# A change to a kernel

A Trainium2 kernel in raw Bass. Each change is traced through the code before it is run; then its result is given, and at the end why.

## The inputs

The reference program's inputs, by name, type and shape:

~~~text
x: float32 [8, 512, 512]
ctx_1024: float32 [8, 512, 512]
L0_attn_W_attn: float32 [512, 1536]
L0_attn_b_attn: float32 [1536]
L0_attn_W_proj: float32 [512, 512]
L0_attn_b_proj: float32 [512]
L0_attn_q_gamma: float32 [32]
L0_attn_q_beta: float32 [32]
L0_attn_k_gamma: float32 [32]
L0_attn_k_beta: float32 [32]
L0_xattn_Wq: float32 [512, 512]
L0_xattn_bq: float32 [512]
L0_xattn_Wk: float32 [512, 512]
L0_xattn_bk: float32 [512]
L0_xattn_Wv: float32 [512, 512]
L0_xattn_bv: float32 [512]
L0_xattn_Wo: float32 [512, 512]
L0_xattn_bo: float32 [512]
L0_ffn_w_gate: float32 [2048, 512]
L0_ffn_w_up: float32 [2048, 512]
L0_ffn_w_down: float32 [512, 2048]
~~~

## The kernel

This version passes the check below. Parts that the changes do not touch are left out, as marked.

~~~python
from contextlib import ExitStack
import numpy as np
import concourse.bass as bass
from concourse import mybir
F32 = mybir.dt.float32
F32R = mybir.dt.float32r
BF16 = mybir.dt.bfloat16
FP8 = mybir.dt.float8e4
ALU = mybir.AluOpType
ACT = mybir.ActivationFunctionType
AXX = mybir.AxisListType.X
P = 128
NB, S, D = 8, 512, 512
H, HD = 16, 32
F = 2048
NT = S // P
NC = D // P
HG = P // HD
NG = H // HG
NF = F // 512
KF = F // P
ROUNDS = 4
SLOTS = NG * NT
SCALE = float(HD) ** -0.5
EPS = 1e-5
MAGIC = 1.5 * 2.0 ** 23
MASKED = -1e30
RING = 3
REPLACED = -3e38
LO, HI = -1, NB + 2
SIGNALS = ["shared_full", "shared_read", "score_full", "score_read", "turned_full", "turned_read",
# ... lines 32 to 36 left out
class Stages:
    def __init__(self, i):
        def on(b):
            return 0 <= b < NB
        self.self_now, self.self_next, self.self_last = on(i), on(i + 1), on(i - 1)
        self.proj1 = on(i - 1)
        self.cross_now, self.cross_next, self.cross_last = on(i - 2), on(i - 1), on(i - 3)
        self.mlp = on(i - 3)
    def key(self):
        return (self.self_now, self.self_next, self.self_last, self.proj1, self.cross_now, self.cross_next,
                self.cross_last, self.mlp)
def feeds(st, s):
    order = [(src, t) for src in ("x", "x1", "ctx") for t in range(NT)]
    slots = [10, 10, 10, 11, 11, 11, 12, 12, 12, 13, 13, 13]
    return [(k, src, t) for k, (src, t) in enumerate(order) if slots[k] == s
            and (st.self_next if src == "x" else st.cross_next)]
def all_feeds(st):
    return [f for s in range(SLOTS) for f in feeds(st, s)]
def self_group(st, s):
    g = s // NT + 1
    return g if (st.self_next if g == NG else st.self_now) else None
def cross_group(st, s):
    g = s // NT + 1
    return g if (st.cross_next if g == NG else st.cross_now) else None
def mlp_chunk(st, s, early):
    t, r = (s - 4) // 3, (s - 4) % 3
    return [(t, 2 * r + (not early))] if st.mlp and s >= 4 and t < NT and r < 2 else []
def mlp_down(st, s):
    return [(s - 6) // 3] if st.mlp and s >= 6 and (s - 6) % 3 == 0 else []
def early_units(st, s):
    u = []
    if st.mlp and s < NT:
        u += [("cross_oT", s), ("cross_out", s)]
    if st.proj1 and s < NT:
        u += [("self_oT", s), ("self_out", s)]
    if st.mlp and 1 <= s <= NT:
        u.append(("x2T", s - 1))
    for t, n in mlp_chunk(st, s, True):
        u += [("gate", t, n), ("up", t, n)]
    if s % NT == 3 and cross_group(st, s):
        u += [("cross_k", cross_group(st, s), t) for t in range(NT)] + [("cross_q", s + 1)]
    return u
def late_units(st, s):
    u = []
    if (s + 2) % NT and (st.cross_now if s + 2 < SLOTS else st.cross_next):
        u.append(("cross_q", s + 2))
    if (s + 1) % NT and st.self_now:
        u.append(("self_q", s + 1))
    u += [("feed", *f) for f in feeds(st, s)]
    for t in mlp_down(st, s):
        u += [("hT", t, q) for q in range(NF)]
    for t, n in mlp_chunk(st, s, False):
        u += [("gate", t, n), ("up", t, n)]
    g = self_group(st, s)
    if g:
        u += [("self_qkv", g, t) for t in ((0, 1, 2, 3), (), (), ())[s % NT]]
    for t in mlp_down(st, s):
        u.append(("down", t))
    g = cross_group(st, s)
    if g:
        u += [("cross_qkv", g, t) for t in ((), (0, 1), (2, 3), ())[s % NT]]
    g = self_group(st, s)
    if s % NT == 3 and g:
        u += [("self_k", g, t) for t in range(NT)] + [("self_q", s + 1)]
    return u
def shared_units(st, s):
    return early_units(st, s) + late_units(st, s)
ACT_READS = {"cross_oT": 1, "self_oT": 1, "hT": 1, "x2T": 1, "gate": 2, "up": 1, "self_qkv": 3, "cross_qkv": 2,
             "self_k": 1, "cross_k": 1, "self_q": 1, "cross_q": 1, "feed": 1}
STACKED = {"self_q", "self_k", "cross_q", "cross_k"}
STAGES = 3
ROUND_ORDER = [("max", j) for j in range(HG)] + [("replace", j) for j in range(HG)]
LAST_ORDER = [("max", 0)] + [step for j in range(1, HG) for step in (("max", j), ("replace", j - 1))] + [("replace", HG - 1)]
class Counts:
    def __init__(self, st):
        self.order, self.given = {}, {}
# ... lines 113 to 115 left out
        self.apply_self, self.apply_cross = apply_self, apply_cross
        self.bank, self.before = {}, {}
        held = [None, None]
        n = 0
        self.oT_before, out = {}, None
        self.stacked = [u for s in range(SLOTS) for u in shared_units(st, s) if u[0] in STACKED]
        for s in range(SLOTS):
            for u in shared_units(st, s):
                if u[0].endswith("_oT"):
                    self.oT_before[u] = out
                elif u[0].endswith("_out"):
                    out = u
                self.bank[u], self.before[u] = n % 2, held[n % 2]
                held[n % 2] = u
                n += 1
# ... lines 131 to 168 left out
    def _add(self, name, label):
        self.order.setdefault(name, {})[label] = len(self.order.get(name, {})) + 1
    def two_before(self, name, label):
        return max(0, self.order[name][label] - 2)
    def plan(self, name, label):
        self._add(name, label)
    def upto(self, name, label, each=1):
        return each * self.order.get(name, {}).get(label, 0)
    def step(self, name, label, each=1):
        self.given[name] = self.given.get(name, 0) + 1
        assert self.order[name][label] == self.given[name], (name, label)
        return each
    def end(self):
        for name, labels in self.order.items():
            assert self.given.get(name, 0) == len(labels), (name, self.given.get(name, 0), len(labels))
def decoder_layer(nc, x, ctx_in, W_attn, b_attn, W_proj, b_proj, q_gamma, q_beta, k_gamma, k_beta,
# ... lines 185 to 188 left out
    wa_dram = nc.dram_tensor("wa_by_group", (NG, P, NC, 3, P), F32, kind="Internal").ap()
    wc_dram = nc.dram_tensor("wc_by_group", (NG, P, NC, 3, P), F32, kind="Internal").ap()
    x1_rows = nc.dram_tensor("x1_rows", (NB * S, D), F32, kind="Internal").ap()
    x2_rows = nc.dram_tensor("x2_rows", (NB * S, D), F32, kind="Internal").ap()
    with ExitStack() as keep:
        def sb(name, shape, dt=F32, stack=keep):
            return stack.enter_context(nc.sbuf_tensor(name, shape, dt))
        def sem(name, stack=keep):
            return stack.enter_context(nc.semaphore(name))
        banks = [keep.enter_context(nc.psum_tensor(f"bank{k}", [P, 512], F32)) for k in range(8)]
# ... lines 199 to 220 left out
        w_group = sb("w_group", [P, NC, 3 * P])
        feed = [sb(f"feed{k}", [P, D]) for k in range(RING)]
        xT = sb("xT", [P, NC, S])
        x1T = sb("x1T", [P, NC, S])
# ... lines 225 to 247 left out
        oT = sb("oT", [P, NC, P])
        xres, x1res = feed[0], feed[1]
        x2T = sb("x2T", [P, NT, NC, P], BF16)
        mstat = sb("mstat", [P, 6])
        mv, mcol = sb("mv", [P, 2]), sb("mcol", [P, 8])
        gate_scale, up_amax = sb("gate_scale", [P, NT, 2]), sb("up_amax", [P, NT])
        th, uc = sb("th", [P, 512]), sb("uc", [P, 512])
        x2t, x2h = th, uc
        hh = sb("hh", [P, NF, 512])
        hmx, hcol = sb("hmx", [P, NF]), sb("hcol", [P, 4])
        hT = sb("hT", [P, KF, P], BF16)
        x2res = sb("x2res", [P, D])
        fstat, fmv, fcol = sb("fstat", [P, 6]), sb("fmv", [P, 2]), sb("fcol", [P, 4])
        sems = {n: sem(n) for n in SIGNALS}
        nums = [s.num for s in sems.values()]
        assert max(nums) - min(nums) == len(nums) - 1
        with nc.Block() as block:
            @block.vector
            def _(dve):
                for v in (*sv, *cv):
                    dve.memset(v[:, :, :, HD:HD + 1], 1.0)
        def one_iteration(i, st):
            C = Counts(st)
            upto, step = C.upto, C.step
            (shared_full, shared_read, score_full, score_read, turned_full, turned_read, smax, sexp, sbias, cbias,
             cexp, topk, so_full, so_recip, so_norm, crest, cprob, co_full,
             co_recip, co_norm, sq_done, rstd_done, shat_done, sumsq_done, dve_rows, pool_rows, feed_stats, feed_pool,
             h_dve, h_pool, rmax_done, w_in) = (sems[n] for n in SIGNALS[:32])
            head_affine, stage_high, stage_low = (sems[n] for n in ("head_affine", "stage_high", "stage_low"))
            feed_in = [sems[f"feed_in{k}"] for k in range(RING)]
            xres_in, x1res_in, x1_out, x2_out, x2res_in, y_out = (sems[n] for n in (
                "xres_in", "x1res_in", "x1_out", "x2_out", "x2res_in", "y_out"))
            def rows(ap, b, t):
                return ap[bass.ds(b * S + t * P, P), :]
            fs = all_feeds(st)
            ring = {f: n for n, f in enumerate(fs)}
            normed = [f for f in fs if f[1] != "ctx"]
            for f in fs:
                C.plan(f"feed_in{ring[f] % RING}", f)
            for f in normed:
                for k in range(2):
                    C.plan("feed_stats", (f, k))
                for k in range(5):
                    C.plan("feed_pool", (f, k))
            was = [g for g in range(1, NG + 2) if (st.self_next if g >= NG else st.self_now)]
            wcs = [g for g in range(1, NG + 2) if (st.cross_next if g >= NG else st.cross_now)]
            uses = sorted([(4 * (g - 1) - 1, "self", g) for g in was] + [(4 * (g - 1) + 1, "cross", g) for g in wcs if g <= NG])
            loads = [(max(0, at), which, g, (uses[k - 1][1] + "_qkv", uses[k - 1][2], NT - 1) if k else None)
                     for k, (at, which, g) in enumerate(uses) if (which, g) != ("self", 1)]
            for _, which, g, _ in loads:
                C.plan("w_in", (which, g))
            for g in was:
                if g <= NG:
                    C.plan("sq_done", g)
                    C.plan("sumsq_done", g)
                    C.plan("rstd_done", (g, 0))
# ... lines 304 to 348 left out
            def freed(eng, u):
                b = C.before[u]
                if b is None:
                    return
                if b[0] in ACT_READS:
                    eng.wait_ge(shared_read, upto("shared_read", (b, ACT_READS[b[0]] - 1)))
                elif b[0] == "cross_out":
                    eng.wait_ge(dve_rows, upto("dve_rows", ("x2", b[1])))
                elif b[0] == "self_out":
                    eng.wait_ge(dve_rows, upto("dve_rows", ("x1", b[1])))
                else:
                    eng.wait_ge(h_dve, upto("h_dve", ("out", b[1])))
            def source(u):
                kind, t = u[0], (u[2] if u[0].endswith("_k") else u[1] % NT)
                x_ = {"self_k": sx[:, t, 1, :], "cross_k": cqk[:, t, P:2 * P], "cross_q": cqk[:, t, 0:P],
                      "self_q": sx[:, t, 2 * (u[1] // NT % 2), :]}[kind]
                return x_.rearrange("p (h d) -> p h d", d=HD).unsqueeze(2).to_broadcast([P, HG, 2, HD])
            def parts_of(u, low):
                buf = stage[C.stacked.index(u) % STAGES]
                return buf[:, :, 2 * low:2 * low + 2, :] if u[0].endswith("_q") else buf[:, :, low::2, :]
            def four(ap):
                return ap.rearrange("p (c n) -> p c n", c=4)
            with nc.Block() as block:
                @block.sync
                def _(sp):
                    def load_weights(which, g, before):
                        if before:
                            sp.wait_ge(shared_full, upto("shared_full", before))
                        sp.dma_start(w_group[:].rearrange("p c (k n) -> p c k n", k=3),
                                     (wa_dram if which == "self" else wc_dram)[g % NG]).then_inc(
                                         w_in, step("w_in", (which, g), 16))
                    def load_feed(f):
                        k, src, t = f
                        n = ring[f]
                        if n >= RING:
                            sp.wait_ge(shared_full, upto("shared_full", ("feed", *fs[n - RING])))
                        if st.proj1:
                            sp.wait_ge(x1_out, upto("x1_out", NT - 1, 16))
                        a, b = {"x": (x_rows, i + 1), "x1": (x1_rows, i - 1), "ctx": (ctx_rows, i - 1)}[src]
                        sp.dma_start(feed[n % RING][:], rows(a, b, t)).then_inc(feed_in[n % RING], step(f"feed_in{n % RING}", f, 16))
                    pending = list(fs)
                    for s in range(SLOTS):
# ... lines 391 to 427 left out
                    if st.self_next:
                        sp.wait_ge(w_in, upto("w_in", ("self", NG + 1), 16))
                @block.tensor
                def _(pe):
                    def free(name, read, label):
                        if C.two_before(name, label):
                            pe.wait_ge(read, C.two_before(name, label))
                    def probs_self(m, j):
                        qt = m % NT
                        pe.wait_ge(sexp, upto("sexp", (m, j)))
                        free("turned_read", turned_read, ("self", m, j))
                        for k in range(qt + 1):
                            mm = pe.transpose(turned_ps[j % 2][:, k * P:(k + 1) * P], sP[j][:, k * P:(k + 1) * P], ident[:])
                        mm.then_inc(turned_full, step("turned_full", ("self", m, j)))
                    def values_self(m, j):
                        qt, g = m % NT, (m // NT) % NG
                        pe.wait_ge(turned_read, upto("turned_read", ("self", m, j)))
                        if j == 0 and m - 1 in C.apply_self:
                            pe.wait_ge(so_norm, upto("so_norm", m - 1))
                        for k in range(qt + 1):
                            mm = pe.matmul(so_ps[:, j * (HD + 1):(j + 1) * (HD + 1)], sPT[j % 2][:, k * P:(k + 1) * P],
                                           sv[g % 2][:, k, j, :], start=k == 0, stop=k == qt)
                        if j == HG - 1:
                            mm.then_inc(so_full, step("so_full", m))
                    def scores_self(s, j):
                        qt = s % NT
                        free("score_read", score_read, ("self", s, j))
                        if s and not j:
                            pe.wait_ge(shared_read, upto("shared_read", (("self_q", s), 0)))
                        pe.matmul(score_ps[j % 2][:, 0:(qt + 1) * P], sq_stack[:, j, :], sk_stack[:, j, 0:(qt + 1) * P],
                                  start=True, stop=False)
                        pe.matmul(score_ps[j % 2][:, qt * P:(qt + 1) * P], ident16[:], mask16[:], start=False,
                                  stop=True).then_inc(score_full, step("score_full", ("self", s, j)))
                    def probs_cross(m, j):
                        pe.wait_ge(cprob, upto("cprob", (m, j)))
                        free("turned_read", turned_read, ("cross", m, j))
                        for k in range(NT):
                            mm = pe.transpose(turned_ps[j % 2][:, k * P:(k + 1) * P], cS[m % 2][j][:, k * P:(k + 1) * P], ident[:])
                        mm.then_inc(turned_full, step("turned_full", ("cross", m, j)))
                    def values_cross(m, j):
                        g = (m // NT) % NG
                        pe.wait_ge(turned_read, upto("turned_read", ("cross", m, j)))
                        if j == 0 and m - 1 in C.apply_cross:
                            pe.wait_ge(co_norm, upto("co_norm", m - 1))
                        for k in range(NT):
                            mm = pe.matmul(co_ps[:, j * (HD + 1):(j + 1) * (HD + 1)], cPT[j % 2][:, k * P:(k + 1) * P],
                                           cv[g % 2][:, k, j, :], start=k == 0, stop=k == NT - 1)
                        if j == HG - 1:
                            mm.then_inc(co_full, step("co_full", m))
                    def scores_cross(n, j):
                        free("score_read", score_read, ("cross", n, j))
                        if not j:
                            pe.wait_ge(shared_read, upto("shared_read", (("cross_q", n), 0)))
                        pe.matmul(score_ps[j % 2][:], cq_stack[:, j, :], ck_stack[:, j, :], start=True,
                                  stop=True).then_inc(score_full, step("score_full", ("cross", n, j)))
                    def turn(ps, src):
                        for c in range(4):
                            mm = pe.transpose(ps[:, c * P:(c + 1) * P], src(c), ident[:])
                        return mm
                    def unit(u, s):
                        ps = shared_ps[C.bank[u]]
                        freed(pe, u)
# ... lines 490 to 520 left out
                        elif kind == "self_qkv":
                            g, t = u[1], u[2]
                            if t == 0:
                                pe.wait_ge(w_in, upto("w_in", ("self", g), 16))
                                if g == NG:
                                    pe.wait_ge(shared_read, upto("shared_read", (("feed", 3, "x", 3), 0)))
                            for part in range(3):
                                at = part * D + (g % NG) * P
# ... lines 529 to 533 left out
                        elif kind == "cross_qkv":
                            g, t = u[1], u[2]
                            if t == 0:
                                pe.wait_ge(w_in, upto("w_in", ("cross", g), 16))
                                if g == NG:
                                    pe.wait_ge(shared_read, upto("shared_read", (("feed", 11, "ctx", 3), 0)))
                            at = (g % NG) * 3 * P
                            pe.matmul(ps[:, 0:3 * P], ones16[32:35, :], bias16[32:35, at:at + 3 * P], start=True, stop=False)
                            for c in range(NC):
# ... lines 543 to 552 left out
                        else:
                            f = u[1:]
                            n = ring[f]
                            if f[1] == "ctx":
                                pe.wait_ge(feed_in[n % RING], upto(f"feed_in{n % RING}", f, 16))
                            else:
                                pe.wait_ge(feed_pool, upto("feed_pool", (f, 4)))
                            mm = turn(ps, lambda c: feed[n % RING][:, c * P:(c + 1) * P])
                        mm.then_inc(shared_full, step("shared_full", u))
                    for s in range(SLOTS):
# ... lines 563 to 569 left out
                        if s - 1 in C.apply_self:
                            values_self(s - 1, HG - 1)
                        for u in early_units(st, s):
                            unit(u, s)
                        for j in range(HG):
                            if s - 1 in C.apply_cross:
                                probs_cross(s - 1, j)
                            if st.cross_now if s < SLOTS - 1 else st.cross_next:
                                scores_cross(s + 1, j)
                            if s - 1 in C.apply_cross and j:
                                values_cross(s - 1, j - 1)
                        if s - 1 in C.apply_cross:
                            values_cross(s - 1, HG - 1)
                        for u in late_units(st, s):
                            unit(u, s)
                @block.scalar
                def _(act):
                    def unit(u):
                        ps = shared_ps[C.bank[u]]
                        kind = u[0]
                        act.wait_ge(shared_full, upto("shared_full", u))
                        def read(k, *a, **kw):
                            return act.activation(*a, **kw).then_inc(shared_read, step("shared_read", (u, k)))
                        if kind in ("cross_oT", "self_oT"):
                            act.wait_ge(shared_full, upto("shared_full", C.oT_before[u]))
                            read(0, oT[:], four(ps[:]), ACT.Copy)
                        elif kind == "x2T":
                            read(0, x2T[:, u[1], :, :], four(ps[:]), ACT.Copy, bias=-MAGIC)
                        elif kind == "gate":
                            if (u[1], u[2]) != (0, 0):
                                prev = (u[1], u[2] - 1) if u[2] else (u[1] - 1, NF - 1)
                                act.wait_ge(h_pool, upto("h_pool", ("r", *prev)))
                            else:
                                act.wait_ge(x2_out, upto("x2_out", NT - 1, 16))
                            if u[2] == 0:
                                act.wait_ge(pool_rows, upto("pool_rows", ("quant", u[1], 1)))
                            read(0, th[:], ps[:], ACT.Tanh, scale=gate_scale[:, u[1], 0:1])
                            if u[1]:
                                act.wait_ge(shared_full, upto("shared_full", ("hT", u[1] - 1, u[2])))
                            read(1, hh[:, u[2], :], ps[:], ACT.Copy, scale=gate_scale[:, u[1], 1:2])
                        elif kind == "up":
                            if (u[1], u[2]) != (0, 0):
                                prev = (u[1], u[2] - 1) if u[2] else (u[1] - 1, NF - 1)
                                act.wait_ge(h_dve, upto("h_dve", ("h", *prev)))
                            read(0, uc[:], ps[:], ACT.Copy)
                        elif kind == "hT":
                            if u[1] and not u[2]:
                                act.wait_ge(shared_full, upto("shared_full", ("down", u[1] - 1)))
                            read(0, hT[:, 4 * u[2]:4 * u[2] + 4, :], four(ps[:]), ACT.Copy, bias=-MAGIC)
                        elif kind in ("self_qkv", "cross_qkv"):
                            g, t = u[1], u[2]
                            if kind == "cross_qkv":
                                if t == 0:
                                    act.wait_ge(stage_low, upto("stage_low", ("cross_q", NT * g - 1)))
                                read(0, cqk[:, t, :], ps[:, 0:2 * P], ACT.Copy)
                                v = cv
                            else:
                                if t == 0:
                                    act.wait_ge(stage_low, max(upto("stage_low", ("self_k", g - 1, NT - 1)),
                                                               upto("stage_low", ("self_q", NT * (g - 1) - 1))))
                                read(0, sx[:, t, 2 * (g % 2), :], ps[:, 0:P], ACT.Copy)
                                read(1, sx[:, t, 1, :], ps[:, P:2 * P], ACT.Copy)
                                v = sv
                            if t == 0 and g >= 2:
                                full, name = (so_full, "so_full") if kind == "self_qkv" else (co_full, "co_full")
                                act.wait_ge(full, upto(name, 4 * (g - 1) - 1))
                            read(ACT_READS[kind] - 1, v[g % 2][:, t, :, 0:HD], ps[:, 2 * P:3 * P].rearrange("p (h d) -> p h d", h=HG), ACT.Copy)
                        elif kind in ("self_k", "cross_k"):
                            read(0, (sk_stack if kind == "self_k" else ck_stack)[:, :, u[2] * P:(u[2] + 1) * P], four(ps[:]), ACT.Copy)
                        elif kind in ("self_q", "cross_q"):
                            read(0, (sq_stack if kind == "self_q" else cq_stack)[:], four(ps[:]), ACT.Copy)
                        elif kind == "feed":
                            dst = {"x": xT, "x1": x1T, "ctx": ctxT}[u[2]]
                            read(0, dst[:, :, u[3] * P:(u[3] + 1) * P], four(ps[:]), ACT.Copy)
                    def high_part(n):
                        u = C.stacked[n]
                        if n >= STAGES:
                            act.wait_ge(shared_full, upto("shared_full", C.stacked[n - STAGES]))
                        if u[0] in ("self_q", "self_k"):
                            act.wait_ge(head_affine, upto("head_affine", (u[1] if u[0] == "self_k" else u[1] // NT, 3)))
                        elif u[0] == "cross_k":
                            act.wait_ge(shared_read, upto("shared_read", (("cross_qkv", u[1], u[2]), 0)))
                        act.activation(parts_of(u, 0), source(u), ACT.Copy).then_inc(stage_high, step("stage_high", u))
                    def staged(units):
                        mine = [C.stacked.index(u) for u in units if u[0] in STACKED]
                        return mine[:STAGES], {C.stacked[n - STAGES]: n for n in mine[STAGES:]}
                    for s in range(SLOTS):
                        m = s - 1
                        for j in range(HG):
# ... lines 659 to 667 left out
                            if st.self_now:
                                n = (s % NT + 1) * P
                                act.wait_ge(score_full, upto("score_full", ("self", s, j)))
                                act.activation(sP[j][:, 0:n], score_ps[j % 2][:, 0:n], ACT.Copy).then_inc(
                                    score_read, step("score_read", ("self", s, j)))
                        before, after = staged(early_units(st, s))
                        for n in before:
                            high_part(n)
                        for u in early_units(st, s):
                            if u[0] in ACT_READS:
                                unit(u)
                            if u in after:
                                high_part(after[u])
                        for j in range(HG):
                            if m in C.apply_cross:
                                act.wait_ge(turned_full, upto("turned_full", ("cross", m, j)))
                                act.activation(cPT[j % 2][:], turned_ps[j % 2][:], ACT.Copy).then_inc(
                                    turned_read, step("turned_read", ("cross", m, j)))
                            if st.cross_now if s < SLOTS - 1 else st.cross_next:
                                act.wait_ge(score_full, upto("score_full", ("cross", s + 1, j)))
                                act.activation(cS[(s + 1) % 2][j][:], score_ps[j % 2][:], ACT.Copy).then_inc(
                                    score_read, step("score_read", ("cross", s + 1, j)))
                            if st.cross_now:
                                act.wait_ge(cbias, upto("cbias", s))
                                act.wait_ge(topk, upto("topk", (s, 0, "replace", j)))
                                act.activation(cS[s % 2][j][:], cS[s % 2][j][:], ACT.Exp, bias=cnb[s % 2][:, j:j + 1],
                                               scale=SCALE).then_inc(cexp, step("cexp", (s, j)))
                            if st.self_now:
                                n = (s % NT + 1) * P
                                act.wait_ge(sbias, upto("sbias", s))
                                act.activation(sP[j][:, 0:n], sP[j][:, 0:n], ACT.Exp, bias=snb[:, j:j + 1],
                                               scale=SCALE).then_inc(sexp, step("sexp", (s, j)))
                            if j == 1:
                                before, after = staged(late_units(st, s))
                                for n in before:
                                    high_part(n)
                        for u in late_units(st, s):
                            if u[0] in ACT_READS:
                                unit(u)
                            if u in after:
                                high_part(after[u])
                @block.vector
                def _(dve):
                    def top_step(s, r, half, j):
                        src = cS[s % 2][j] if r == 0 else cW[j]
                        if half == "max":
                            if r == 0:
                                dve.wait_ge(score_read, upto("score_read", ("cross", s, j)))
                                if s:
                                    dve.wait_ge(cbias, upto("cbias", s - 1))
# ... lines 718 to 728 left out
                    def top_half(s, r, half):
                        if st.cross_now:
                            for j in range(HG):
                                top_step(s, r, half, j)
                    def row_maxima(s):
                        if st.cross_now:
                            dve.wait_ge(topk, upto("topk", (s, 0, "max", HG - 1)))
                            dve.wait_ge(cbias, upto("cbias", s - 1))
                            dve.tensor_copy(rowmax[:], top8[:, :, 0]).then_inc(rmax_done, step("rmax", s))
                    def norm(m, ps, full, recip, done, r_t, o_t, name):
                        qt, g = m % NT, (m // NT) % NG
                        dve.wait_ge(full, upto(name + "_full", m))
                        o = ps[:, 0:HG * (HD + 1)].rearrange("p (h d) -> p h d", h=HG)
                        dve.wait_ge(done, upto(name + "_norm", m - 1))
                        dve.reciprocal(r_t[:], o[:, :, HD]).then_inc(recip, step(name + "_recip", m))
                        dve.wait_ge(recip, upto(name + "_recip", m))
                        if m >= 0 and g == 0:
                            dve.wait_ge(shared_full, upto("shared_full", (("cross_oT" if name == "co" else "self_oT"), qt)))
                        dve.tensor_tensor(o_t[:, qt, g * P:(g + 1) * P].rearrange("p (h d) -> p h d", h=HG), o[:, :, 0:HD],
                                          r_t[:].unsqueeze(2).to_broadcast([P, HG, HD]), ALU.mult).then_inc(
                                              done, step(name + "_norm", m))
                    def cross_rows(s):
# ... lines 751 to 761 left out
                        dve.wait_ge(dve_rows, upto("dve_rows", ("stats", s)))
                        dve.bn_aggr(mv[:], mstat[:]).then_inc(dve_rows, step("dve_rows", ("aggr", s)))
                    def self_rows(s):
                        if s >= NT or not st.proj1:
                            return
                        dve.wait_ge(shared_full, upto("shared_full", ("self_out", s)))
                        dve.wait_ge(xres_in, upto("xres_in", s, 16))
                        dve.tensor_tensor(xres[:], shared_ps[C.bank[("self_out", s)]][:], xres[:], ALU.add).then_inc(
                            dve_rows, step("dve_rows", ("x1", s)))
# ... lines 771 to 802 left out
                    def down(s):
                        for t in mlp_down(st, s):
                            dve.wait_ge(shared_full, upto("shared_full", ("down", t)))
                            dve.wait_ge(x2res_in, upto("x2res_in", t, 16))
                            dve.wait_ge(h_pool, upto("h_pool", ("scale", t)))
                            dve.scalar_tensor_tensor(x2res[:], shared_ps[C.bank[("down", t)]][:], hcol[:, 3:4], x2res[:],
                                                     ALU.mult, ALU.add).then_inc(h_dve, step("h_dve", ("out", t)))
                    def feed_stats_of(s):
                        for f in feeds(st, s):
                            if f[1] == "ctx":
                                continue
                            n, p = ring[f], normed.index(f)
                            dve.wait_ge(feed_in[n % RING], upto(f"feed_in{n % RING}", f, 16))
                            if p:
                                dve.wait_ge(feed_stats, upto("feed_stats", (normed[p - 1], 1)))
                            dve.bn_stats(fstat[:], feed[n % RING][:]).then_inc(feed_stats, step("feed_stats", (f, 0)))
                            dve.wait_ge(feed_stats, upto("feed_stats", (f, 0)))
                            if p:
                                dve.wait_ge(feed_pool, upto("feed_pool", (normed[p - 1], 4)))
                            dve.bn_aggr(fmv[:], fstat[:]).then_inc(feed_stats, step("feed_stats", (f, 1)))
                    def sum_squares(s):
                        g = self_group(st, s)
                        if s % NT == 1 and g:
                            dve.wait_ge(sq_done, upto("sq_done", g))
                            dve.wait_ge(shat_done, upto("shat_done", g - 1))
                            dve.tensor_reduce(srs[:], ssq[:].rearrange("p t k (h d) -> p (t k h) d", d=HD), AXX, ALU.add).then_inc(
                                sumsq_done, step("sumsq_done", g))
                    def norm_cross(m):
                        if m in C.apply_cross:
                            norm(m, co_ps, co_full, co_recip, co_norm, co_r, co, "co")
# ... lines 833 to 865 left out
                def _(pool):
                    def layer_norm(src, dst, mvt, col, name, sem_, label, ready):
                        ready()
                        pool.tensor_scalar(col[:, 0:1], mvt[:, 1:2], 1.0, EPS, ALU.mult, ALU.add).then_inc(sem_, step(name, label(0)))
                        pool.wait_ge(sem_, upto(name, label(0)))
                        pool.tensor_tensor(col[:, 1:2], col[:, 0:1], minus_half[:, 0:1], ALU.pow).then_inc(sem_, step(name, label(1)))
                        pool.wait_ge(sem_, upto(name, label(1)))
                        pool.tensor_tensor(col[:, 2:3], mvt[:, 0:1], col[:, 1:2], ALU.mult).then_inc(sem_, step(name, label(2)))
                        pool.wait_ge(sem_, upto(name, label(2)))
                        pool.tensor_scalar(col[:, 3:4], col[:, 2:3], -1.0, 0.0, ALU.mult, ALU.add).then_inc(sem_, step(name, label(3)))
                        pool.wait_ge(sem_, upto(name, label(3)))
                        return pool.tensor_scalar(dst, src, col[:, 1:2], col[:, 3:4], ALU.mult, ALU.add)
                    def rows_ln(s):
                        if s >= NT or not st.mlp:
                            return
                        def ready():
                            pool.wait_ge(dve_rows, upto("dve_rows", ("aggr", s)))
                            if s:
                                pool.wait_ge(shared_full, upto("shared_full", ("x2T", s - 1)))
                                pool.wait_ge(pool_rows, upto("pool_rows", ("quant", s - 1, 2)))
                        layer_norm(x2t[:], x2h[:], mv, mcol, "pool_rows", pool_rows, lambda k: ("ln", s, k), ready).then_inc(
                            pool_rows, step("pool_rows", ("ln", s, 4)))
                        pool.wait_ge(pool_rows, upto("pool_rows", ("ln", s, 4)))
# ... lines 889 to 902 left out
                    def silu(s, early):
                        for t, n in mlp_chunk(st, s, early):
                            pool.wait_ge(shared_read, upto("shared_read", (("gate", t, n), 1)))
                            pool.tensor_scalar(th[:], th[:], 1.0, 1.0, ALU.add, ALU.mult).then_inc(h_pool, step("h_pool", ("t1", t, n)))
                            pool.wait_ge(h_pool, upto("h_pool", ("t1", t, n)))
                            pool.tensor_tensor(hh[:, n, :], th[:], hh[:, n, :], ALU.mult).then_inc(
                                h_pool, step("h_pool", ("r", t, n)))
                    def inner_quant(s):
                        for t, n in mlp_chunk(st, s, False):
                            if n == NF - 1:
                                pool.wait_ge(h_dve, upto("h_dve", ("inv", t)))
                                if t:
                                    pool.wait_ge(h_dve, upto("h_dve", ("out", t - 1)))
                                pool.tensor_tensor(hcol[:, 3:4], hcol[:, 1:2], wscale[:, 2:3], ALU.mult).then_inc(
                                    h_pool, step("h_pool", ("scale", t)))
                                for q in range(NF):
                                    pool.tensor_scalar(hh[:, q, :], hh[:, q, :], hcol[:, 2:3], MAGIC, ALU.mult, ALU.add).then_inc(
                                        h_pool, step("h_pool", ("q", t, q)))
                    def squares(s):
                        g = self_group(st, s)
                        if s % NT == 1 and g:
                            pool.wait_ge(shared_read, upto("shared_read", (("self_qkv", g, NT - 1), 1)))
                            pool.wait_ge(sumsq_done, upto("sumsq_done", g - 1))
                            x_ = sx[:, :, g % 2:g % 2 + 2, :]
                            pool.tensor_tensor(ssq[:], x_, x_, ALU.mult).then_inc(sq_done, step("sq_done", g))
# ... lines 928 to 941 left out
                    def affine(s):
                        g = self_group(st, s)
                        if s % NT == 2 and g:
                            for k in range(4):
                                part = k // 2
                                pool.wait_ge(*((head_affine, upto("head_affine", (g, k - 1))) if k % 2 else
                                               (shat_done, upto("shat_done", g))))
                                for_all = gb[:, k, :].unsqueeze(1).to_broadcast([P, HG * NT, HD])
                                x_ = sx[:, :, 1 if part else 2 * (g % 2), :].rearrange("p t (h d) -> p t h d", d=HD)
                                pool.tensor_tensor(x_, x_, for_all.rearrange("p (t h) d -> p t h d", h=HG),
                                                   ALU.add if k % 2 else ALU.mult).then_inc(
                                    head_affine, step("head_affine", (g, k)))
                    def low_parts(units):
                        for u in units:
                            if u[0] in STACKED:
                                pool.wait_ge(stage_high, upto("stage_high", u))
                                pool.tensor_tensor(parts_of(u, 1), source(u), parts_of(u, 0).bitcast(F32), ALU.subtract).then_inc(
                                    stage_low, step("stage_low", u))
                    for s in range(SLOTS):
# ... lines 961 to 971 left out
                                pool.wait_ge(crest, upto("crest", (s - 2, HG - 1)))
                            pool.tensor_scalar(cnb[s % 2][:], rowmax[:], -SCALE, 0.0, ALU.mult, ALU.add).then_inc(
                                cbias, step("cbias", s))
                        if st.self_now:
                            pool.wait_ge(smax, upto("smax", (s, HG - 1)))
                            if s:
                                pool.wait_ge(sexp, upto("sexp", (s - 1, HG - 1)))
                            pool.tensor_scalar(snb[:], smx[:], -SCALE, 0.0, ALU.mult, ALU.add).then_inc(sbias, step("sbias", s))
                        low_parts(early_units(st, s))
                        inner_quant(m)
                        squares(s)
                        affine(s)
                        silu(s, True)
                        head_norm(s)
                        rows_ln(s)
                        for f in feeds(st, s):
                            if f[1] == "ctx":
                                continue
                            n, p = ring[f], normed.index(f)
                            def ready():
                                pool.wait_ge(feed_stats, upto("feed_stats", (f, 1)))
                                if p:
                                    pool.wait_ge(feed_pool, upto("feed_pool", (normed[p - 1], 4)))
                            layer_norm(feed[n % RING][:], feed[n % RING][:], fmv, fcol, "feed_pool", feed_pool, lambda k: (f, k),
                                       ready).then_inc(feed_pool, step("feed_pool", (f, 4)))
                        low_parts(late_units(st, s))
            C.end()
        def iteration(i, st):
            one_iteration(i, st)
            nc.gpsimd.sem_clear(range(min(nums), max(nums) + 1))
            nc.all_engine_barrier()
        steady = [i for i in range(LO, HI + 1) if Stages(i).key() == Stages(3).key()]
        for i in range(LO, steady[0]):
# ... lines 1005 to 1009 left out
def setup(nc, T):
# ... lines 1011 to 1014 left out
    with ExitStack() as tmp:
        def sb(name, shape, dt=F32):
            return tmp.enter_context(nc.sbuf_tensor(name, shape, dt))
        def sem(name):
            return tmp.enter_context(nc.semaphore(name))
# ... lines 1020 to 1030 left out
        NBIAS = 4 + 3 * NG
        with nc.Block() as block:
            @block.sync
            def _(sp):
# ... lines 1035 to 1060 left out
                for g in range(NG):
                    for part in range(3):
                        sp.dma_start(wc_dram[g, :, :, part, :],
                                     wcT[:, :, part, g * P:(g + 1) * P]).then_inc(s_out, 16)
                sp.wait_ge(s_out, 2 * 3 * NG * 16)
                sp.wait_ge(s_res, 5 * 16)
            @block.gpsimd
# ... lines 1068 to 1082 left out
            def _(dve):
                dve.wait_ge(s_w, 16)
                for c in range(NC):
                    dve.tensor_reduce(hmean[:, c, :], wnat[:, c, 0:2 * D].rearrange("p (h d) -> p h d", d=HD),
                                      AXX, ALU.add).then_inc(s_mean, 1)
                dve.wait_ge(s_b, 16 * (1 + 3 * NG + 2))
                dve.tensor_reduce(hmean[0:1, NC, :], brow[:, 0:2 * D].rearrange("p (h d) -> p h d", d=HD),
                                  AXX, ALU.add).then_inc(s_mean, 1)
# ... lines 1091 to 1112 left out
            def _(pe):
                pe.wait_ge(s_const, 3)
                for k in range(4):
                    pe.wait_ge(s_x[k % 2], 16 * (k // 2 + 1))
                    for o in range(NC):
                        n = k * NC + o
                        if n >= 2:
                            pe.wait_ge(s_xa, n - 1)
                        for c in range(NC):
                            mm = pe.transpose(banks[n % 2][:, c * P:(c + 1) * P], wx[k % 2][:, o, c * P:(c + 1) * P], ident[:])
                        mm.then_inc(s_xp, 1)
            @block.scalar
            def _(act):
                for k in range(4):
                    for o in range(NC):
                        n = k * NC + o
                        act.wait_ge(s_xp, n + 1)
                        dst = woT[:, :, o * P:(o + 1) * P] if k == 3 else wcT[:, :, k, o * P:(o + 1) * P]
                        act.activation(dst, banks[n % 2][:].rearrange("p (c n) -> p c n", c=NC), ACT.Copy).then_inc(s_xa, 1)
    with ExitStack() as tmp:
        def sem(name):
            return tmp.enter_context(nc.semaphore(name))
        natural = [tmp.enter_context(nc.sbuf_tensor(f"wnat{k}", [P, 16, 512], F32)) for k in range(3)]
        scratch = tmp.enter_context(nc.sbuf_tensor("scratch", [P, F], BF16))
        ones32 = tmp.enter_context(nc.sbuf_tensor("ones32b", [P, P], F32))
        sums = tmp.enter_context(nc.sbuf_tensor("sums", [P, 3, 4], F32))
        sum3 = tmp.enter_context(nc.sbuf_tensor("sum3", [P, 3], F32))
        winv = tmp.enter_context(nc.sbuf_tensor("winv", [P, 3], F32))
# ... lines 1141 to 1144 left out
            def _(sp):
                for k, w in enumerate((T["w_gate"], T["w_up"])):
                    sp.dma_start(natural[k][:], w.rearrange("(o p) n -> p o n", p=P)).then_inc(s_in[k], 16)
                sp.dma_start(natural[2][:].rearrange("p (a q) n -> p a (q n)", a=4),
                             T["w_down"].rearrange("(a p) n -> p a n", p=P)).then_inc(s_in[2], 16)
            @block.gpsimd
            def _(pool):
                pool.memset(ones32[:], 1.0).then_inc(s_one, 1)
# ... lines 1153 to 1185 left out
            def _(pe):
                pe.wait_ge(s_one, 1)
                pe.wait_ge(s_sum, 1)
                pe.matmul(banks[7][:, 0:3], ones32[:], sum3[:], start=True, stop=True).then_inc(s_p, 1)
                for n in range(48):
                    k, u = n // 16, n % 16
                    if n >= 4:
                        pe.wait_ge(s_a, n - 3)
                    pe.wait_ge(s_q, 2 * n + 2)
                    for b in range(4):
                        mm = pe.transpose(banks[n % 4][:, b * P:(b + 1) * P], natural[k][:, u, b * P:(b + 1) * P], ident[:])
                    mm.then_inc(s_p, 1)
NAMES = ["x", "ctx_1024", "L0_attn_W_attn", "L0_attn_b_attn", "L0_attn_W_proj", "L0_attn_b_proj",
# ... lines 1199 to 1201 left out
def kernel(**inputs):
# ... lines 1203 to 1206 left out
    for name in NAMES:
        a = np.ascontiguousarray(inputs[name])
        arrays[f"in_{name}"] = a
        args.append(nc.dram_tensor(f"in_{name}", a.shape, mybir.dt.from_np(a.dtype), kind="ExternalInput").ap())
    out = nc.dram_tensor("out_y", (NB, S, D), F32, kind="ExternalOutput").ap()
# ... lines 1212 to 1215 left out
~~~

## The check

Each version is built for the chip and then run in the instruction-level simulator with its race detector on. The run must end, and the outputs must be finite and agree with the reference within bounds. A version can fail by a data race, a semaphore race, a deadlock, NaN or inf, wrong values, a read of memory that it has not written, or a refusal by the build. The simulator fills memory that was never written with NaN and refuses most reads of bytes that still belong to an earlier tile.

## Change 1, to the kernel above

~~~diff
--- before.py
+++ after.py
@@ -76,31 +76,37 @@
     if s % NT == 3 and cross_group(st, s):
         u += [("cross_k", cross_group(st, s), t) for t in range(NT)] + [("cross_q", s + 1)]
     return u
+def mid_units(st, s):
+    u = []
+    if (s + 1) % NT and st.self_now:
+        u.append(("self_q", s + 1))
+    g = self_group(st, s)
+    if g:
+        u += [[("self_qkv", g, t) for t in range(NT - 1)], [("self_qkv", g, NT - 1)], [],
+              [("self_k", g, t) for t in range(NT)]][s % NT]
+    g = cross_group(st, s)
+    if g:
+        u += [("cross_qkv", g, t) for t in ((), (), range(NT), ())[s % NT]]
+    return u
+def mid_chunk(st, s, j):
+    u = mid_units(st, s)
+    return [u[k] for k in range(len(u)) if k * HG // len(u) == j]
 def late_units(st, s):
     u = []
     if (s + 2) % NT and (st.cross_now if s + 2 < SLOTS else st.cross_next):
         u.append(("cross_q", s + 2))
-    if (s + 1) % NT and st.self_now:
-        u.append(("self_q", s + 1))
     u += [("feed", *f) for f in feeds(st, s)]
     for t in mlp_down(st, s):
         u += [("hT", t, q) for q in range(NF)]
     for t, n in mlp_chunk(st, s, False):
         u += [("gate", t, n), ("up", t, n)]
-    g = self_group(st, s)
-    if g:
-        u += [("self_qkv", g, t) for t in ((0, 1, 2, 3), (), (), ())[s % NT]]
     for t in mlp_down(st, s):
         u.append(("down", t))
-    g = cross_group(st, s)
-    if g:
-        u += [("cross_qkv", g, t) for t in ((), (0, 1), (2, 3), ())[s % NT]]
-    g = self_group(st, s)
-    if s % NT == 3 and g:
-        u += [("self_k", g, t) for t in range(NT)] + [("self_q", s + 1)]
+    if s % NT == 3 and self_group(st, s):
+        u.append(("self_q", s + 1))
     return u
 def shared_units(st, s):
-    return early_units(st, s) + late_units(st, s)
+    return early_units(st, s) + mid_units(st, s) + late_units(st, s)
 ACT_READS = {"cross_oT": 1, "self_oT": 1, "hT": 1, "x2T": 1, "gate": 2, "up": 1, "self_qkv": 3, "cross_qkv": 2,
              "self_k": 1, "cross_k": 1, "self_q": 1, "cross_q": 1, "feed": 1}
 STACKED = {"self_q", "self_k", "cross_q", "cross_k"}
@@ -257,7 +263,8 @@
         hmx, hcol = sb("hmx", [P, NF]), sb("hcol", [P, 4])
         hT = sb("hT", [P, KF, P], BF16)
         x2res = sb("x2res", [P, D])
-        fstat, fmv, fcol = sb("fstat", [P, 6]), sb("fmv", [P, 2]), sb("fcol", [P, 4])
+        fstat = sb("fstat", [P, 6])
+        fmv, fcol = [sb(f"fmv{k}", [P, 2]) for k in range(RING)], [sb(f"fcol{k}", [P, 4]) for k in range(RING)]
         sems = {n: sem(n) for n in SIGNALS}
         nums = [s.num for s in sems.values()]
         assert max(nums) - min(nums) == len(nums) - 1
@@ -291,7 +298,7 @@
                     C.plan("feed_pool", (f, k))
             was = [g for g in range(1, NG + 2) if (st.self_next if g >= NG else st.self_now)]
             wcs = [g for g in range(1, NG + 2) if (st.cross_next if g >= NG else st.cross_now)]
-            uses = sorted([(4 * (g - 1) - 1, "self", g) for g in was] + [(4 * (g - 1) + 1, "cross", g) for g in wcs if g <= NG])
+            uses = sorted([(4 * (g - 1) - 1, "self", g) for g in was] + [(4 * (g - 1) + 2, "cross", g) for g in wcs if g <= NG])
             loads = [(max(0, at), which, g, (uses[k - 1][1] + "_qkv", uses[k - 1][2], NT - 1) if k else None)
                      for k, (at, which, g) in enumerate(uses) if (which, g) != ("self", 1)]
             for _, which, g, _ in loads:
@@ -576,6 +583,8 @@
                                 probs_cross(s - 1, j)
                             if st.cross_now if s < SLOTS - 1 else st.cross_next:
                                 scores_cross(s + 1, j)
+                            for u in mid_chunk(st, s, j):
+                                unit(u, s)
                             if s - 1 in C.apply_cross and j:
                                 values_cross(s - 1, j - 1)
                         if s - 1 in C.apply_cross:
@@ -678,6 +687,9 @@
                                 unit(u)
                             if u in after:
                                 high_part(after[u])
+                        before, after = staged(mid_units(st, s))
+                        for n in before:
+                            high_part(n)
                         for j in range(HG):
                             if m in C.apply_cross:
                                 act.wait_ge(turned_full, upto("turned_full", ("cross", m, j)))
@@ -697,10 +709,13 @@
                                 act.wait_ge(sbias, upto("sbias", s))
                                 act.activation(sP[j][:, 0:n], sP[j][:, 0:n], ACT.Exp, bias=snb[:, j:j + 1],
                                                scale=SCALE).then_inc(sexp, step("sexp", (s, j)))
-                            if j == 1:
-                                before, after = staged(late_units(st, s))
-                                for n in before:
-                                    high_part(n)
+                            for u in mid_chunk(st, s, j):
+                                unit(u)
+                                if u in after:
+                                    high_part(after[u])
+                        before, after = staged(late_units(st, s))
+                        for n in before:
+                            high_part(n)
                         for u in late_units(st, s):
                             if u[0] in ACT_READS:
                                 unit(u)
@@ -817,9 +832,9 @@
                                 dve.wait_ge(feed_stats, upto("feed_stats", (normed[p - 1], 1)))
                             dve.bn_stats(fstat[:], feed[n % RING][:]).then_inc(feed_stats, step("feed_stats", (f, 0)))
                             dve.wait_ge(feed_stats, upto("feed_stats", (f, 0)))
-                            if p:
-                                dve.wait_ge(feed_pool, upto("feed_pool", (normed[p - 1], 4)))
-                            dve.bn_aggr(fmv[:], fstat[:]).then_inc(feed_stats, step("feed_stats", (f, 1)))
+                            if p >= RING:
+                                dve.wait_ge(feed_pool, upto("feed_pool", (normed[p - RING], 4)))
+                            dve.bn_aggr(fmv[p % RING][:], fstat[:]).then_inc(feed_stats, step("feed_stats", (f, 1)))
                     def sum_squares(s):
                         g = self_group(st, s)
                         if s % NT == 1 and g:
@@ -978,6 +993,7 @@
                                 pool.wait_ge(sexp, upto("sexp", (s - 1, HG - 1)))
                             pool.tensor_scalar(snb[:], smx[:], -SCALE, 0.0, ALU.mult, ALU.add).then_inc(sbias, step("sbias", s))
                         low_parts(early_units(st, s))
+                        low_parts(mid_units(st, s))
                         inner_quant(m)
                         squares(s)
                         affine(s)
@@ -990,9 +1006,9 @@
                             n, p = ring[f], normed.index(f)
                             def ready():
                                 pool.wait_ge(feed_stats, upto("feed_stats", (f, 1)))
-                                if p:
-                                    pool.wait_ge(feed_pool, upto("feed_pool", (normed[p - 1], 4)))
-                            layer_norm(feed[n % RING][:], feed[n % RING][:], fmv, fcol, "feed_pool", feed_pool, lambda k: (f, k),
+                                if p >= RING:
+                                    pool.wait_ge(feed_pool, upto("feed_pool", (normed[p - RING], 4)))
+                            layer_norm(feed[n % RING][:], feed[n % RING][:], fmv[p % RING], fcol[p % RING], "feed_pool", feed_pool, lambda k: (f, k),
                                        ready).then_inc(feed_pool, step("feed_pool", (f, 4)))
                         low_parts(late_units(st, s))
             C.end()
~~~

### Trace

1. The diff, hunk by hunk.
   - `mid_units`/`mid_chunk` are new. `self_q(s+1)`, `self_qkv`, `cross_qkv` and `self_k` move there from `late_units`. `self_q(s+1)` for s%4==3 stays late.
   - `shared_units` becomes early + mid + late, which alters the bank alternation and `C.stacked`.
   - `fmv`, `fcol` become rings of 3 (+48 bytes of payload); `fstat` stays single.
   - The cross weight load moves from slot 4(g-1)+1 to 4(g-1)+2 (`w_group`, `w_in`).
   - PE and ACT run `mid_chunk` inside the cross head loop. ACT stages mid high parts before that loop and late ones after it.
   - DVE and Pool feed waits go from one feed back to three back.
   - Pool runs `low_parts(mid_units)` after the early low parts.

2. Are all mid units issued once and in order? HG = 128/32 = 4.
   - s%4==0: `self_q`, `self_qkv` 0,1,2, so j = 0,1,2,3.
   - s%4==1: `self_q`, `self_qkv` 3, so j = 0 and 2.
   - s%4==2: `self_q` and four `cross_qkv`, with k*4//5 = 0,0,1,2,3.
   - s%4==3: four `self_k`, one per j.
   The index never decreases and never exceeds 3, so PE and ACT follow the list. Pool takes the same list in order, so the printed unit order agrees on the three queues.

3. Stage buffers: is one overwritten early? In slot 3 the stacked order is `cross_k`×4, `cross_q(4)`, `self_k`×4, then late `cross_q(5)`, `self_q(4)`. The first three `self_k` high parts wait for shared_full of `cross_k` 2, `cross_k` 3 and `cross_q(4)`, which PE issues before its loop. The fourth is in `after` and runs once `self_k` 0 is read at j=0, satisfying `C.stacked[n - STAGES]`. Both late ones follow every mid unit. No buffer is reused before its PE reader.

4. Does an earlier write to `sx` or `cqk` destroy operands?
   - `self_qkv(g)` starts at slot 4(g-1). Its t=0 wait names `stage_low` of `self_k(g-1,3)`, made in slot 4(g-1)-1, and of `self_q(4(g-1)-1)`, made in slot 4(g-1)-2. The q halves alternate as `2*(g%2)`, and `self_q(4(g-1))` uses the other half.
   - `cross_qkv(1)` is in slot 2; its wait names `cross_q(3)`, late in slot 1. For g=4 it is slot 14 and `cross_q(15)`, late in slot 13. Consumers `cross_k(g,·)` come in early slot 4(g-1)+3.
   These closing waits count Pool's reads; ACT's high-part reads precede them.

5. Stacks and values: `sq_stack` is rewritten by `self_q(s+1)` in slot s. ACT waits for that unit's shared_full, which PE issues after all `scores_self(s, j)`. `sk_stack` in slot 3 is covered likewise. The Trainium skill's TensorE page says matmuls start and complete in program order, so this holds. For `sv`, `so_full` of 4(g-1)-1 comes from `values_self(s-1, HG-1)` before the early units; for `cv`, the `co_full` wait names a slot already passed. Both close.

6. Input columns: `self_qkv(4)` is now slot 12 and waits for the read of feed `(3,x,3)`, late in slot 11. `cross_qkv(4)` is slot 14 and waits for `(11,ctx,3)`, late in slot 13. Group 3 reads `xT` in slots 8 and 9 and `x1T`/`ctxT` in slot 10; the feed writes come late in slots 10–13, after those matmuls. No feed lies behind its own consumer.

7. `w_group` has one buffer. Uses sort as self1 at -1, cross1 at 2, self2 at 3, cross2 at 6. The cross1 load waits shared_full of `self_qkv(1,3)`, slot 1; self2's waits `cross_qkv(1,3)`, slot 2. That orders the overwrite. Could SP reach the load only after something that needs slot 2 or slot 10 late units? For slot 10, `load_feed` of ring 3 waits for feed 0, a late unit of slot 10; were it ahead of the cross3 load in SP, PE would stall at `cross_qkv(3)`. SP's loop body is left out, so this remains open.

8. Feed rings: p=0,1,2 use three separate `fmv`/`fcol`. At p=3 DVE waits `(normed[0], 4)` = 5 before writing `fmv[0]`, and Pool waits the same before `fcol[0]`. `fstat` is guarded by `feed_stats(p-1, 1)`. Pool's first wait for p=1 is 6: it needs all five increments of p=0 plus its own, and nothing later is issued, so no other increment can stand in. PE's wait at 5 may see the sixth outstanding, but the skill's PSUM page describes the GpSimd queue as strict FIFO, and `("q", t, q)` increments already run unguarded back to back. `fmv[k]` is written by `bn_aggr` before `layer_norm` through `feed_stats(f, 1)`. No hole.

9. PSUM banks: slot 0's sequence is cross_oT, cross_out, self_oT, self_out, self_q(1), self_qkv 0. `self_qkv` 0 shares a bank with `self_out` and waits `dve_rows ("x1", 0)`. Might DVE reach `self_rows` only after `norm_cross`, which needs `co_full` from that PE loop? The earlier version's slot 3 had self_out, x2T, cross_k 0 in early units, so `cross_k` 0 already waited on `("x1", 3)` before the loop. `self_rows` thus cannot wait on this loop in DVE's order, provided the call order is the same each slot. This cycle closes.

10. Pool in slot 1: `squares` waits `self_qkv(g,3)` read 1, now ACT j=2. Before j=2 ACT needs `cbias` and `sbias`, which Pool issues ahead of `squares`, and `topk (s,0,"replace",j)` from DVE. PE needs `cprob(0, j)`. DVE's `sum_squares(1)` waits on `sq_done`. If it preceded the round-0 replaces, the cycle would be DVE, Pool, ACT, DVE. Nothing printed puts it there; the DVE call order is left out.

11. Pool in slots 7 and 11: `low_parts(mid)` needs the fourth `self_k` high part, after ACT j=0, and early `silu` comes later. ACT j=0 needs round-0 `topk`, `sbias` and a turned tile. No printed code from Pool after this point feeds these. A DVE wait on early `silu` ahead of them is unseen. In slot 3 `head_affine(g,3)` was produced in slot 2, so `high_part` does not wait forward.

12. Weighing: data ordering closes throughout, and counts and units agree. The riskiest new access is `self_qkv` t=3 in slot 1 feeding `squares`; its memory is closed by `pool.wait_ge(shared_read, upto("shared_read", (("self_qkv", g, NT - 1), 1)))`. The residual risk is a wait cycle through the unseen SP or DVE call order, which no printed line establishes. The forecast is a pass, with deadlock as the main alternative.

Verdict before the run: it passes the check (chance of passing: 66 in 100).

### Result

The version passed the check.

## Why change 1 passed

A near version deadlocked:

~~~text
DeadlockException: Deadlock detected!
simulate(): machine quiescent with 46 timeline(s) still parked — deadlock:
  core 0 I-10048: parked on SemWait { wait: SyncWait { sync_type: semaphore, id: 126, ant_name: Some("score_read"), wait_mode: sem_ge_imm, wait_value: Some(15), wait_reg: None }, receive_overhead_ns: 11 }
  core 0 I-11587: parked on SemWait { wait: SyncWait { sync_type: semaphore, id: 159, ant_name: Some("stage_high"), wait_mode: sem_ge_imm, wait_value: Some(4), wait_reg: None }, receive_overhead_ns: 35 }
[cut]
~~~

From that version to this one:

~~~diff
--- before.py
+++ after.py
@@ -79,14 +79,13 @@
 def mid_units(st, s):
     u = []
-    if s == 13:
-        u += [("feed", *f) for f in feeds(st, s)]
     if (s + 1) % NT and st.self_now:
         u.append(("self_q", s + 1))
     g = self_group(st, s)
     if g:
-        u += [[("self_qkv", g, t) for t in range(NT)], [], [], [("self_k", g, t) for t in range(NT)]][s % NT]
+        u += [[("self_qkv", g, t) for t in range(NT - 1)], [("self_qkv", g, NT - 1)], [],
+              [("self_k", g, t) for t in range(NT)]][s % NT]
     g = cross_group(st, s)
     if g:
-        u += [("cross_qkv", g, t) for t in ((), (0, 1), (2, 3), ())[s % NT]]
+        u += [("cross_qkv", g, t) for t in ((), (), range(NT), ())[s % NT]]
     return u
 def mid_chunk(st, s, j):
@@ -97,6 +96,5 @@
     if (s + 2) % NT and (st.cross_now if s + 2 < SLOTS else st.cross_next):
         u.append(("cross_q", s + 2))
-    if s != 13:
-        u += [("feed", *f) for f in feeds(st, s)]
+    u += [("feed", *f) for f in feeds(st, s)]
     for t in mlp_down(st, s):
         u += [("hT", t, q) for q in range(NF)]
@@ -301,5 +299,5 @@
             was = [g for g in range(1, NG + 2) if (st.self_next if g >= NG else st.self_now)]
             wcs = [g for g in range(1, NG + 2) if (st.cross_next if g >= NG else st.cross_now)]
-            uses = sorted([(4 * (g - 1) - 1, "self", g) for g in was] + [(4 * (g - 1) + 1, "cross", g) for g in wcs if g <= NG])
+            uses = sorted([(4 * (g - 1) - 1, "self", g) for g in was] + [(4 * (g - 1) + 2, "cross", g) for g in wcs if g <= NG])
             loads = [(max(0, at), which, g, (uses[k - 1][1] + "_qkv", uses[k - 1][2], NT - 1) if k else None)
                      for k, (at, which, g) in enumerate(uses) if (which, g) != ("self", 1)]
~~~

The tightest place is ACT's wait at the first `cross_qkv` of a group: `act.wait_ge(stage_low, upto("stage_low", ("cross_q", NT * g - 1)))`. For g=1 it needs Pool's low part of `cross_q(3)`, a late unit of slot 1. Change 1 stages late high parts only after ACT's whole head loop, so that wait must not stand inside slot 1's loop. `u += [("cross_qkv", g, t) for t in ((), (), range(NT), ())[s % NT]]` keeps it in slot 2.

The near version had `((), (0, 1), (2, 3), ())`. In slot 1 its mid units were `self_q(2)`, `cross_qkv(1,0)`, `cross_qkv(1,1)`, at j = 0, 1, 2. At j=1 ACT waits for Pool's low part; Pool waits for `stage_high`; ACT would issue that high part after the loop.

With self and cross both active, the stacked order is `self_q(1)`, `cross_q(2)`, `self_q(2)`, `cross_q(3)`, which gives the printed `stage_high` 4. Counting four self and four cross scores per slot, slot 1's cross reads are 13 to 16. ACT stops after 14, so the printed 15 stays unmet. The pair is likely, since the waiting engines are not printed and the `score_read` plan is left out. The rule is in the code: an in-order queue cannot wait for work that it issues later.

The trace in hindsight. The forecast was right. Step 4 decided it: "its wait names `cross_q(3)`, late in slot 1", with `cross_qkv(1)` in slot 2. It used that wait only against an overwrite of `cqk` and did not join it to the late high parts moved behind the loop; step 12 named the access that feeds `squares` as the riskiest and left the residual risk to the unseen SP or DVE call order. Steps 7, 9, 10 and 11 rested on the SP or DVE call order, which is left out; the pass settles those wait cycles for the simulator's run, and nothing about the chip.

To carry over. When units move into a loop and their operand staging moves behind it, check each wait inside the loop against the increments that the same queue issues, directly or through another engine, only after the loop.
